# A change to a kernel

A Trainium2 kernel in Tile for eight cores. Each change is traced through the code before it is run; then its result is given, and at the end why.

## The inputs

From the reference program:

~~~python
kernel_name = 'mk_adj_preln_d2_adj_128_77babb'
~~~

The reference program's inputs, by name, type and shape, before any split over the cores:

~~~text
x: bfloat16 [8, 2048, 128]
adj: bfloat16 [2048, 2048]
L0_gnn_Theta1: bfloat16 [640, 128]
L0_gnn_bias: bfloat16 [128]
L1_gnn_w: bfloat16 [128, 128]
L1_gnn_a_src: bfloat16 [128]
L1_gnn_a_dst: bfloat16 [128]
~~~

## The kernel

This version passes the check below.

~~~python
from concourse import mybir, bass, libnrt
A = mybir.AluOpType
AF = mybir.ActivationFunctionType
BF = mybir.dt.bfloat16
F32 = mybir.dt.float32
E = mybir.EngineType
NB = 16
EPS = 1e-5
SAFE = 13.0
def input_shard_spec():
    return {"x": (("core_a", "core_b", "hbm"), None, None)}
def route(arm, dst_rank):
    lg = arm.logical - arm.logical % 8 + dst_rank
    lg %= libnrt.TRN2_NUM_CORES_PER_NODE
    pd = libnrt.logical_to_physical_core_id(lg, arm.node_id_4, trn_type="TRN2")
    ps = arm.pa.phys
    pa = libnrt.PhysicalAddress.from_phys(pd)
    assert pd // 8 == ps // 8
    return pa, libnrt.get_dma_mask_from_physical(ps, pd)
def arrivals(arm, dst_rank):
    n = 0
    base = arm.logical - arm.logical % 8
    pd = libnrt.logical_to_physical_core_id((base + dst_rank) % 128, arm.node_id_4, trn_type="TRN2")
    for r in range(1, 8):
        ps = libnrt.logical_to_physical_core_id((base + r) % 128, arm.node_id_4, trn_type="TRN2")
        n += libnrt.get_dma_mask_from_physical(ps, pd).bit_count()
    return n
def kernel(tc, ins, outs):
    nc = tc.nc
    x, adj = ins["x"], ins["adj"]
    out = outs[0]
    pid = nc.partition_id()
    def rows(ap):
        return ap.rearrange("(c p t) f -> p c t f", c=4, t=4)
    groups = [list(range(8))]
    with tc.sbuf_pool(name="sb", bufs=1) as sb, tc.sbuf_pool(name="wk", bufs=3) as wk, \
            tc.psum_pool(name="pp", bufs=2) as pp:
        xs = sb.tile([128, NB, 128], BF, name="xs")
        adjs = sb.tile([128, NB, 2048], BF, name="adjs")
        a = [adjs[:, k, :] for k in range(NB)]
        a2 = [adjs[:, 2 * k:2 * k + 2, :].rearrange("p a b -> p (a b)") for k in range(NB // 2)]
        th = sb.tile([128, 5, 128], BF, name="th")
        wext = sb.tile([128, 129], BF, name="wext")
        bias = sb.tile([128, 128], BF, name="bias")
        nc.vector.memset(bias[:], 0.0)
        biasb = sb.tile([128, 128], BF, name="biasb")
        one0 = sb.tile([128, 128], BF, name="one0")
        nc.vector.memset(one0[:], 0.0)
        nc.vector.memset(one0[0:1, :], 1.0)
        zer = sb.tile([128, 512], BF, name="zer")
        nc.vector.memset(zer[:], 0.0)
        asd = sb.tile([128, 2, 128], BF, name="asd")
        for c in range(4):
            nc.sync.dma_start(out=xs[:, 4 * c:4 * c + 4, :], in_=rows(x[0])[:, c])
        av = rows(adj)
        for k in range(NB):
            if k < NB - 1:
                nc.sync.dma_start(out=a[k], in_=av[:, k // 4, k % 4])
            else:
                for q in range(4):
                    nc.sync.dma_start(out=a[k][:, 512 * q:512 * q + 512], in_=av[:, k // 4, k % 4, 512 * q:512 * q + 512])
            if k == 2:
                nc.sync.dma_start(out=bias[0:1, :], in_=ins["L0_gnn_bias"].rearrange("(a f) -> a f", a=1))
                nc.sync.dma_start(out=th[:], in_=ins["L0_gnn_Theta1"].rearrange("(m f) o -> f m o", m=5))
        nc.sync.dma_start(out=wext[:, 0:128], in_=ins["L1_gnn_w"][:, :])
        nc.sync.dma_start(out=asd[:, 0, :], in_=ins["L1_gnn_a_src"].rearrange("(a f) -> a f", a=1).to_broadcast([128, 128]))
        nc.sync.dma_start(out=asd[:, 1, :], in_=ins["L1_gnn_a_dst"].rearrange("(a f) -> a f", a=1).to_broadcast([128, 128]))
        evt = sb.tile([128, 8, 512], BF, name="evt")
        idn = sb.tile([128, 128], BF, name="idn")
        nc.gpsimd.memset(idn[:], 0.0)
        nc.gpsimd.affine_select(out=idn[:], in_=idn[:], pattern=[[-1, 128]], compare_op=A.not_equal,
                                fill=1.0, base=0, channel_multiplier=1)
        mone = sb.tile([128, 1], F32, name="mone")
        nc.gpsimd.memset(mone[:], -1.0)
        epst = sb.tile([128, 1], F32, name="epst")
        nc.gpsimd.memset(epst[:], EPS)
        def layernorm(src, dst, nd):
            n = src.shape[1]
            st = wk.tile([128, 4, 6], F32, name="st")
            mv = wk.tile([128, 4, 2], F32, name="mv")
            for t in range(n):
                nc.vector.bn_stats(st[:, t, :], src[:, t, :])
                nc.vector.bn_aggr(mv[:, t, :], st[:, t, :])
            rs = wk.tile([128, 4], F32, name="rs")
            nc.scalar.activation(rs[:, 0:n], mv[:, 0:n, 1], AF.Ln, bias=epst[:])
            nc.scalar.activation(rs[:, 0:n], rs[:, 0:n], AF.Exp, scale=-0.5)
            if nd < n:
                nm = wk.tile([128, 4], F32, name="nm")
                nc.vector.scalar_tensor_tensor(nm[:, nd:n], mv[:, nd:n, 0], -1.0, rs[:, nd:n], A.mult, A.mult)
            if nd:
                tmp = wk.tile([128, 4, 128], BF, name="lnt", bufs=1)
                for t in range(nd):
                    nc.vector.tensor_scalar(tmp[:, t, :], src[:, t, :], mv[:, t, 0:1], rs[:, t:t + 1], A.subtract, A.mult)
                nc.vector.tensor_scalar(dst[:, 0:nd, :], tmp[:, 0:nd, :], 0.0, None, A.max)
            for t in range(nd, n):
                nc.scalar.activation(dst[:, t, :], src[:, t, :], AF.Relu, bias=nm[:, t:t + 1], scale=rs[:, t:t + 1])
        nc.scalar.preload_act_table_set("natural_log_exp_and_others")
        h0 = [sb.tile([128, 4, 128], BF, name=f"h0_{c}") for c in range(4)]
        h0T = [sb.tile([128, 8, 128], BF, name=f"h0T_{c}") for c in range(2)]
        with tc.manual_schedule(engines={mybir.EngineType.Activation}):
            for c in range(4):
                layernorm(xs[:, 4 * c:4 * c + 4, :], h0[c][:], 4 if c == 0 else 2)
        t24 = wk.tile([128, 128], F32, name="t24", bufs=1)
        nc.vector.tensor_tensor(t24[:], th[:, 2, :], th[:, 4, :], A.add)
        thA = sb.tile([128, 128], BF, name="thA")
        nc.vector.tensor_tensor(thA[:], th[:, 0, :], t24[:], A.subtract)
        thB = sb.tile([128, 128], BF, name="thB")
        nc.vector.tensor_tensor(thB[:], th[:, 1, :], th[:, 3, :], A.add)
        thC = sb.tile([128, 128], BF, name="thC")
        nc.vector.tensor_scalar(thC[:], t24[:], 2.0, None, A.mult)
        mB = [sb.tile([128, 4, NB, 128], BF, name=f"mB{jc}") for jc in range(4)]
        wv = [a[k].rearrange("p (c q t) -> p c t q", c=4, t=4) for k in range(NB)]
        p1T = [sb.tile([128, 512], BF, name=f"p1T{c}") for c in range(4)]
        p1v = [p1T[c][:].rearrange("p (q t) -> p t q", t=4) for c in range(4)]
        xb = sb.tile([128, NB, 128], BF, name="xb")
        with tc.psum_pool(name="p1", bufs=1) as p1:
            acc = [p1.tile([128, 512], F32, name=f"acc{q}") for q in range(4)]
            for w in range(10):
                nc.tensor.matmul(acc[w % 4][:], lhsT=zer[:, 0:128], rhs=zer[:], start=True, stop=True)
            ms = tc.manual_schedule(engines={E.PE, E.DVE, E.Activation, E.Pool})
            Z = h0
            pz = [None] * 4
            def zB(c):
                pz[c] = pp.tile([128, 4, 128], F32, name=f"pz{c}", tag="pz" if c < 2 else "pt")
                for t in range(4):
                    nc.tensor.matmul(pz[c][:, t, :], lhsT=h0T[c // 2][:, 4 * (c % 2) + t, :], rhs=thB[:], start=(t == 0), stop=False,
                                     skip_group_check=True)
            mo = sb.tile([128, 4, 8, 128], BF, name="mo")
            par, sub = pid % 2, pid // 2
            def maskT(g):
                pt = pp.tile([128, 4, 2, 128], BF, name="pt")
                for m in range(2):
                    own = adjs[:, bass.ds(4 * g + 2 * m + par, 1), :].rearrange("p a (c q t) -> p c t (a q)", c=4, t=4)
                    for jc in range(4):
                        nc.tensor.transpose(pt[:, jc, m, :], own[:, jc, bass.ds(sub, 1), :].rearrange("p a q -> p (a q)"), idn[:])
                nc.vector.tensor_scalar(mo[:, :, 2 * g:2 * g + 2, :], pt[:], 0.0, None, A.is_gt)
            for k in range(NB):
                if k == NB - 1:
                    ms.__enter__()
                for q in range(4):
                    nc.tensor.matmul(acc[q][:], lhsT=h0[k // 4][:, k % 4, :], rhs=a[k][:, 512 * q:512 * q + 512],
                                     start=(k == 0), stop=(k == NB - 1))
                if k in (3, 7, 11):
                    maskT(k // 4)
                if k in (4, 5):
                    h = k - 4
                    pt = pp.tile([128, 8, 128], BF, name="pt")
                    for j in range(8):
                        nc.tensor.transpose(pt[:, j, :], h0[2 * h + j // 4][:, j % 4, :], idn[:])
                    nc.scalar.copy(h0T[h][:], pt[:])
                if k == 5:
                    px = pp.tile([128, 128], F32, name="pb", tag="pz")
                    nc.tensor.matmul(px[:], lhsT=one0[:], rhs=bias[:], start=True, stop=True)
                    nc.vector.tensor_copy(biasb[:], px[:])
                if k in (6, 7, 8, 9):
                    c = k - 6
                    px = pp.tile([128, 4, 128], F32, name="px", tag="pz")
                    for t in range(4):
                        nc.tensor.matmul(px[:, t, :], lhsT=h0T[c // 2][:, 4 * (c % 2) + t, :], rhs=thA[:], start=(t == 0), stop=True,
                                         skip_group_check=True)
                    for t in range(4):
                        nc.vector.tensor_tensor(xb[:, 4 * c + t, :], px[:, t, :], biasb[:], A.add)
                if k in (10, 11, 12, 13):
                    zB(k - 10)
            def zC(c, ev):
                for t in range(4):
                    nc.tensor.matmul(pz[c][:, t, :], lhsT=p1v[c][:, t, :], rhs=thC[:], start=False, stop=True,
                                     skip_group_check=True)
                if ev:
                    ev(Z[c][:], pz[c][:])
                else:
                    nc.vector.tensor_copy(Z[c][:, 0:2, :], pz[c][:, 0:2, :])
                    nc.scalar.copy(Z[c][:, 2:4, :], pz[c][:, 2:4, :])
            cc_cm = tc.collective(replica_groups=groups, shared_outs=[m[:] for m in mB], sems=4)
            cc = cc_cm.__enter__()
            def bcast(jc):
                cc.remote_dma_broadcast_einops(mB[jc][:].rearrange("p j (h m) f -> p (j h) (m f)", h=2),
                                               mo[:, jc].rearrange("p a b -> p (a b)"),
                                               remote_sem=cc.sems[jc], repeat="R p f -> S p R f")
            nc.vector.tensor_copy(p1T[0][:], acc[0][:])
            nc.scalar.copy(p1T[1][:], acc[1][:])
            nc.vector.tensor_copy(p1T[2][:], acc[2][:])
            nc.scalar.copy(p1T[3][:, 0:256], acc[3][:, 0:256])
            zC(0, nc.scalar.copy)
            nc.vector.tensor_copy(p1T[3][:, 256:512], acc[3][:, 256:512])
            zC(1, nc.vector.tensor_copy)
            zC(2, nc.scalar.copy)
            zC(3, None)
        wa = sb.tile([128, 2], F32, name="wa")
        wsb = sb.tile([128, 128], BF, name="wsb")
        wsq = sb.tile([128, 4], BF, name="wsq")
        safe = sb.tile([128, 1], F32, name="safe")
        unsafe = sb.tile([128, 1], mybir.dt.int32, name="unsafe")
        flag = []
        def avec():
            for q in range(2):
                tmp = wk.tile([128, 128], F32, name="wtmp", bufs=1)
                nc.vector.tensor_tensor(tmp[:], wext[:, 0:128], asd[:, q, :], A.mult)
                nc.vector.reduce_sum(wa[:, q:q + 1], tmp[:], axis=mybir.AxisListType.X)
            nc.vector.memset(wsb[:], 1.0)
            nc.vector.tensor_tensor(wsq[:, 0:2], wa[:], wa[:], A.mult)
        def guard():
            pf = pp.tile([128, 2], F32, name="pf", tag="pt")
            nc.tensor.matmul(pf[:], lhsT=wsb[:], rhs=wsq[:, 0:2], start=True, stop=True)
            nc.vector.reduce_sum(safe[:], pf[:], axis=mybir.AxisListType.X)
            nc.vector.tensor_scalar(safe[:], safe[:], SAFE, None, A.is_le)
            nc.vector.tensor_scalar(unsafe[:], safe[:], -1.0, 1.0, A.mult, A.add)
            nc.vector.tensor_scalar(wa[:], wa[:], safe[:], None, A.mult)
            nc.vector.tensor_scalar(wext[:, 0:128], wext[:, 0:128], safe[:], None, A.mult)
            nc.vector.tensor_copy(wext[:, 128:129], wa[:, 1:2])
            nc.vector.tensor_scalar(wsb[:], wsb[:], wa[:, 0:1], None, A.mult)
        x1all = sb.tile([128, NB, 128], F32, name="x1")
        x1 = [x1all[:, 4 * c:4 * c + 4, :] for c in range(4)]
        hh = [sb.tile([128, 4, 129], BF, name=f"hh{c}") for c in range(4)]
        dq = [sb.tile([128, 4], F32, name=f"dq{c}") for c in range(4)]
        dv = [sb.tile([128, 4], F32, name=f"dv{c}") for c in range(4)]
        r = sb.tile([128, 4, 512], BF, name="r")
        h2T = [p1T[c][:].rearrange("p (a b) -> p a b", a=4) for c in range(4)]
        pzs, lns, sd = {}, {}, {}
        order = [[(u, k) for u in range(2) for k in range(17)],
                 [(u, k) for ks in (range(12), range(12, 17)) for u in range(2) for k in ks]]
        def hop2(g, lo, hi):
            c, h = g // 2, g % 2
            if lo == 0:
                pzs[g] = pp.tile([128, 2, 128], F32, name="pz")
            for n, (u, k) in list(enumerate(order[g == 0]))[lo:hi]:
                t = 2 * h + u
                o = pzs[g][:, u, :]
                if k < NB:
                    nc.tensor.matmul(o, lhsT=wv[k][:, c, t, :], rhs=Z[k // 4][:, k % 4, :], start=(n == 0), stop=False, skip_group_check=True)
                else:
                    nc.tensor.matmul(o, lhsT=idn[:], rhs=xb[:, 4 * c + t, :], start=False, stop=True, skip_group_check=True)
        def xv(g):
            return x1[g // 2][:, 2 * (g % 2):2 * (g % 2) + 2, :]
        def post1(g):
            nc.vector.scalar_tensor_tensor(xv(g), pzs[g][:], 0.0, xs[:, 2 * g:2 * g + 2, :], A.max, A.add)
            st = wk.tile([128, 4, 6], F32, name="st")
            mv = wk.tile([128, 4, 2], F32, name="mv")
            for t in range(2):
                nc.vector.bn_stats(st[:, t, :], xv(g)[:, t, :])
            for t in range(2):
                nc.vector.bn_aggr(mv[:, t, :], st[:, t, :])
            rs = wk.tile([128, 4], F32, name="rs")
            lns[g] = mv, rs
        def post1b(g):
            mv, rs = lns[g]
            nc.scalar.activation(rs[:, 0:2], mv[:, 0:2, 1], AF.Ln, bias=epst[:])
            nc.scalar.activation(rs[:, 0:2], rs[:, 0:2], AF.Exp, scale=-0.5)
        def post2(g):
            mv, rs = lns[g]
            nm = wk.tile([128, 4], F32, name="nm")
            nc.vector.scalar_tensor_tensor(nm[:, 0:2], mv[:, 0:2, 0], -1.0, rs[:, 0:2], A.mult, A.mult)
            h2 = wk.tile([128, 2, 128], BF, name="h2", bufs=3)
            for t in range(2):
                nc.scalar.activation(h2[:, t, :], xv(g)[:, t, :], AF.Relu, bias=nm[:, t:t + 1], scale=rs[:, t:t + 1])
            lns[g] = h2
        def post3(g):
            c, h = g // 2, g % 2
            pt = pp.tile([128, 2, 128], BF, name="pt")
            for t in range(2):
                nc.tensor.transpose(pt[:, t, :], lns[g][:, t, :], idn[:])
            nc.scalar.copy(h2T[c][:, 2 * h:2 * h + 2, :], pt[:])
        def post4(g, between=None):
            c, h = g // 2, g % 2
            b = slice(2 * h, 2 * h + 2)
            ps = pp.tile([128, 258], F32, name="ps", tag="pt")
            for t in range(2):
                nc.tensor.matmul(ps[:, 256 + t:257 + t], lhsT=h2T[c][:, 2 * h + t, :], rhs=wext[:, 128:129], start=True, stop=True)
            nc.tensor.matmul(ps[:, 0:256], lhsT=wsb[:], rhs=h2T[c][:, b, :].rearrange("p a b -> p (a b)"), start=True, stop=True)
            if between:
                between()
            ph = pp.tile([128, 2, 128], F32, name="ph", tag="pt")
            for t in range(2):
                nc.tensor.matmul(ph[:, t, :], lhsT=h2T[c][:, 2 * h + t, :], rhs=wext[:, 0:128], start=True, stop=True)
            nc.scalar.activation(dq[c][:, b], ps[:, 256:258], AF.Exp, scale=0.8)
            nc.scalar.activation(r[:, c].rearrange("p (h m q) -> p m h q", h=2, m=2)[:, h], ps[:, 0:256].rearrange("p (h q) -> p h q", h=2),
                                 AF.Exp, scale=0.8)
            nc.scalar.activation(dv[c][:, b], ps[:, 256:258], AF.Exp, scale=0.2)
            sd[g] = ph
        def post5(g, act=False):
            c, h = g // 2, g % 2
            for t in range(2):
                o, v = hh[c][:, 2 * h + t, 0:128], dv[c][:, 2 * h + t:2 * h + t + 1]
                if act or t == 1:
                    nc.scalar.activation(o, sd[g][:, t, :], AF.Copy, scale=v)
                else:
                    nc.vector.tensor_scalar(o, sd[g][:, t, :], v, None, A.mult)
            nc.scalar.copy(hh[c][:, 2 * h:2 * h + 2, 128], dv[c][:, 2 * h:2 * h + 2])
        spare = [evt[:].rearrange("p a b -> p (a b)")]
        def ts(jc, ics, b0=0, b1=4, h=None):
            ni = len(ics)
            if h is None:
                if ni == 2:
                    tt = spare.pop()
                else:
                    tt = wk.tile([128, 2048], BF, name="tt", bufs=3)[:]
                tt = tt[:, 0:2048 * ni].rearrange("p (n j f) -> p n j f", n=ni, j=4)
                h = {"tt": tt}
                for n, ic in enumerate(ics):
                    h[ic] = (mB[jc][:].rearrange("p j (h c m) f -> p c j h (m f)", h=2, c=4)[:, ic],
                             tt[:, n].rearrange("p j (h f) -> p j h f", h=2))
            for t in range(b0, b1):
                nc.vector.tensor_scalar(h["tt"][:, :, t, :], r[:, ics[0]:ics[-1] + 1, :], dq[jc][:, t:t + 1], 1.0, A.mult, A.max)
            return h
        zed = {}
        def zs(jc, ics, b0=0, b1=4, h=None):
            h = ts(jc, ics, 0, 0) if h is None else h
            for t in range(b0, b1):
                nc.scalar.activation(h["tt"][:, :, t, :], r[:, ics[0]:ics[-1] + 1, :],
                                     AF.Relu, scale=dq[jc][:, t:t + 1], bias=mone[:])
            for ic in ics:
                zed[jc, ic] = h[ic][1]
            return h
        def tm(h, ic, eng=None, b=slice(0, 4), z=False, i=slice(0, 256)):
            m, w = h[ic][0][:, b, :, i], h[ic][1][:, b, :, i]
            (eng or nc.vector).tensor_tensor(w if z else m, m, w, A.mult)
        def P(jc, jb, ic, ib):
            return mB[jc][:, jb, 8 * (ib % 2) + 2 * ic + ib // 2, :]
        pg = {}
        done = {}
        def gat(ic, jcs, p2, half=(0, 1)):
            if ic not in pg:
                pool, tag = [(p2, "pg0"), (p2, "pg1"), (pp, "pz"), (pp, "pt")][ic]
                pg[ic] = [pool.tile([128, 2, 129], F32, name=f"pg{ic}_{h}", tag=tag) for h in range(2)]
                done[ic] = [0, 0]
            for jc in jcs:
                jc, z = jc if isinstance(jc, tuple) else (jc, False)
                for h in half:
                    done[ic][h] += 1
                for jb in range(4):
                    for t in range(4):
                        if t // 2 in half:
                            n = done[ic][t // 2]
                            nc.tensor.matmul(pg[ic][t // 2][:, t % 2, :], lhsT=zed[jc, ic][:, jb, t % 2, 128 * (t // 2):128 * (t // 2) + 128] if z else P(jc, jb, ic, t),
                                             rhs=hh[jc][:, jb, :], start=(n == 1 and jb == 0 and t % 2 == 0),
                                             stop=(n == (4, 4, 5, 6)[ic] and jb == 3), skip_group_check=True)
        res = {}
        tmps, rcs = {}, {}
        def fin1(ic, hs=None):
            if ic not in tmps:
                tmps[ic] = wk.tile([128, 4, 128], F32, name="fint", bufs=1)
                rcs[ic] = wk.tile([128, 4], F32, name="rc")
            rc = rcs[ic]
            for h in range(2) if hs is None else [hs]:
                nc.vector.reciprocal(rc[:, 2 * h:2 * h + 2], pg[ic][h][:, :, 128])
                for t in range(2):
                    b = 2 * h + t
                    nc.scalar.activation(tmps[ic][:, b, :], pg[ic][h][:, t, 0:128], AF.Copy, scale=rc[:, b:b + 1])
        def slow():
            wide = a2
            d, e = [wide[k].bitcast(F32) for k in range(2)]
            ng, ar = wide[2][:, 0:2048], wide[2][:, 2048:4096]
            hs = wide[3][:, 0:2048].rearrange("p (k f) -> p k f", f=128)
            pe = wide[3][:, 2048:4096]
            pT = wide[4][:, 0:2048].rearrange("p (k f) -> p k f", f=128)
            w0, wr, ones = [wide[4][:, 2048 + 128 * n:2176 + 128 * n] for n in range(3)]
            aa = wide[4][:, 2432:2688].rearrange("p (q f) -> p q f", q=2)
            ws = wide[4][:, 2688:2689]
            v2 = wide[4][:, 2816:4096].bitcast(F32)
            tmp, wv2, sc, mx = v2[:, 0:128], v2[:, 128:130], v2[:, 130:130 + NB], v2[:, 150:152]
            nc.sync.dma_start(out=w0, in_=ins["L1_gnn_w"][:, :])
            for q, n in enumerate(["L1_gnn_a_src", "L1_gnn_a_dst"]):
                nc.sync.dma_start(out=aa[:, q, :], in_=ins[n].rearrange("(a f) -> a f", a=1).to_broadcast([128, 128]))
                nc.vector.tensor_tensor(tmp, w0, aa[:, q, :], A.mult)
                nc.vector.reduce_sum(wv2[:, q:q + 1], tmp, axis=mybir.AxisListType.X)
            nc.vector.tensor_copy(ws, wv2[:, 0:1])
            nc.vector.memset(ones, 1.0)
            nc.vector.tensor_scalar(wr, ones, wv2[:, 1:2], None, A.mult)
            for c in range(4):
                p = pp.tile([128, 4, 128], F32, name="pd", tag="pt")
                nc.tensor.matmul(p[:].rearrange("p a b -> p (a b)"), lhsT=wr, rhs=h2T[c][:, :, :].rearrange("p a b -> p (a b)"), start=True, stop=True)
                nc.vector.tensor_copy(d.rearrange("p (c q t) -> p c t q", c=4, t=4)[:, c], p[:])
                p = pp.tile([128, 4, 128], F32, name="pd", tag="pt")
                for t in range(4):
                    nc.tensor.matmul(p[:, t, :], lhsT=h2T[c][:, t, :], rhs=w0, start=True, stop=True)
                nc.vector.tensor_copy(hs[:, 4 * c:4 * c + 4, :], p[:])
            pv = pe.rearrange("p (c q t) -> p c t q", c=4, t=4)
            p = pp.tile([128, NB], F32, name="pc", tag="pt")
            for k in range(NB):
                nc.tensor.matmul(p[:, k:k + 1], lhsT=h2T[k // 4][:, k % 4, :], rhs=ws, start=(k == 0), stop=True, skip_group_check=True)
            nc.vector.tensor_copy(sc[:, 0:NB], p[:])
            with tc.For_i(0, NB) as k:
                nc.sync.dma_start(out=ar, in_=adj.rearrange("(s t) w -> s t w", t=4)[bass.ds((k // 4) * 128, 128), bass.ds(k % 4, 1), :]
                                  .rearrange("s a w -> s (a w)"))
                nc.vector.tensor_scalar(e, d, sc[:, bass.ds(k, 1)], None, A.add)
                nc.vector.scalar_tensor_tensor(e, e, 0.2, e, A.mult, A.max)
                nc.vector.tensor_scalar(ng, ar, 0.0, -1e38, A.is_le, A.mult)
                nc.vector.tensor_tensor(e, e, ng, A.add)
                nc.vector.reduce_max(mx[:, 0:1], e, axis=mybir.AxisListType.X)
                nc.vector.tensor_scalar(mx[:, 0:1], mx[:, 0:1], -1.0, None, A.mult)
                nc.scalar.activation(pe, e, AF.Exp, bias=mx[:, 0:1])
                nc.vector.reduce_sum(mx[:, 1:2], pe, axis=mybir.AxisListType.X)
                nc.vector.reciprocal(mx[:, 1:2], mx[:, 1:2])
                for b in range(2):
                    p = pp.tile([128, 8, 128], BF, name="pq", tag="pt")
                    for j in range(8):
                        nc.tensor.transpose(p[:, j, :], pv[:, 2 * b + j // 4, j % 4, :], idn[:])
                    nc.vector.tensor_copy(pT[:, 8 * b:8 * b + 8, :], p[:])
                p = pp.tile([128, 128], F32, name="po", tag="pt")
                for j in range(NB):
                    nc.tensor.matmul(p[:], lhsT=pT[:, j, :], rhs=hs[:, j, :], start=(j == 0), stop=(j == NB - 1))
                xk = x1all[:, bass.ds(k, 1), :].rearrange("p a f -> p (a f)")
                nc.vector.scalar_tensor_tensor(xk, p[:], mx[:, 1:2], xk, A.mult, A.add)
        def fin2(ic, h=None):
            if ic not in res:
                res[ic] = wk.tile([128, 4, 128], BF, name="res", bufs=4)
            b = slice(0, 4) if h is None else slice(2 * h, 2 * h + 2)
            nc.vector.tensor_tensor(res[ic][:, b, :], tmps[ic][:, b, :], x1[ic][:, b, :], A.add)
        def fin(ic, h):
            if ic not in res:
                res[ic] = wk.tile([128, 4, 128], BF, name="res", bufs=4)
            rc = wk.tile([128, 4], F32, name="rc")
            nc.vector.reciprocal(rc[:, 0:2], pg[ic][h][:, :, 128])
            for t in range(2):
                b = 2 * h + t
                nc.vector.scalar_tensor_tensor(res[ic][:, b, :], pg[ic][h][:, t, 0:128], rc[:, t:t + 1],
                                               x1[ic][:, b, :], A.mult, A.add)
        ov = out[:, :, :].rearrange("r (c p t) f -> c r p (t f)", c=4, t=4)
        def send(ic, lo=0, hi=4, sem=None):
            sem = ex[0].sems[ic if sem is None else sem]
            lo, hi = 128 * lo, 128 * hi
            src = res[ic][:].rearrange("p a b -> p (a b)")[:, lo:hi]
            for arm in tc.SwitchCoreId([E.Pool], n=256):
                if arm.logical % 8:
                    pa, mask_ = route(arm, 0)
                    ex[0].remote_dma(ev[ic][:, arm.logical % 8, lo:hi], src, remote_sem=sem, pid=pa.pnc, routing_id=pa.rid,
                                     dma_engine_mask=mask_)
                else:
                    if ic == 0:
                        ex[0].wait_entry_barrier(synchronizes=ev)
                    ex[0].wait_inc(sem, arrivals(arm, 0), acquire=[ev[ic][:, 1:8, lo:hi]])
            nc.sync.dma_start(out=ov[ic][0][:, lo:hi], in_=src, cond=pid == 0)
            nc.sync.dma_start(out=ov[ic][1:8, :, lo:hi].rearrange("r p f -> p r f"), in_=ev[ic][:, 1:8, lo:hi], cond=pid == 0)
        ex = []
        ev = [v.rearrange("p (r f) -> p r f", r=8) for v in a2[0:3]] + [evt[:]]
        with tc.psum_pool(name="p2", bufs=2) as p2:
            PL = nc.gpsimd
            hop2(0, 0, 12)
            maskT(3)
            for jc in range(4):
                bcast(jc)
            avec()
            hop2(0, 12, 34)
            H = {}
            def tsq(key, jc, ics, j0, j1):
                for t in range(j0, j1):
                    def f(t=t):
                        H[key] = ts(jc, ics, t, t + 1, H.get(key))
                    yield f
            def arrive(jc):
                return 0, 0, lambda: cc.wait_inc(cc.sems[jc], 16, acquire=[mB[jc][:]])
            queue = [(.26, 1, f) for f in tsq("00", 0, [0], 0, 4)]
            queue += [arrive(0), (0, 1, lambda: tm(H["00"], 0, PL))]
            queue += [(.26, 2, f) for f in tsq("10", 1, [0], 0, 2)]
            queue += [arrive(1), (0, 2, lambda: tm(H["10"], 0, PL, slice(0, 2)))]
            queue += [(.26, 3, f) for f in tsq("10", 1, [0], 2, 4)]
            queue += [(0, 3, lambda: tm(H["10"], 0, PL, slice(2, 4)))]
            queue += [(.26, 3, f) for f in tsq("01", 0, [1], 0, 4)]
            queue += [(0, 3, lambda: tm(H["01"], 1, PL))]
            queue += [(.26, 3, f) for f in tsq("11", 1, [1], 0, 4)]
            queue += [(0, 3, lambda: tm(H["11"], 1, PL, slice(2, 4))), (.57, 3, lambda: tm(H["11"], 1, b=slice(0, 2)))]
            queue += [(.4, 4, f) for f in tsq("2", 2, [0, 1], 0, 2)]
            queue += [(.4, 5, f) for f in tsq("2", 2, [0, 1], 2, 4)]
            queue += [arrive(2), (0, 5, lambda: tm(H["2"], 1, PL))]
            queue += [(.57, 5, lambda b=b: tm(H["2"], 0, b=slice(b, b + 2))) for b in (0, 2)]
            def work(budget, half):
                while queue and queue[0][1] <= half and budget >= queue[0][0] - .05:
                    c, _, f = queue.pop(0)
                    f()
                    budget -= c
            for g in range(7):
                post1(g)
                if g > 0:
                    work(.9 if g < 6 else .6, g - 2)
                    hop2(g + 1, 0, 10)
                    if g == 2:
                        flag.append(nc.values_load(unsafe[0:1, 0:1], min_val=0, max_val=1))
                    post3(g - 1)
                    post1b(g)
                    hop2(g + 1, 10, 20)
                    post4(g - 1)
                    post2(g)
                    work(.35, g - 2)
                    post5(g - 1)
                    hop2(g + 1, 20, 34)
                    if g < 6:
                        work(.6, g - 1)
                else:
                    post1b(g)
                    post2(g)
                    hop2(g + 1, 0, 34)
                    guard()
            post1(7)
            work(.6, 5)
            spare[:0] = a2[3:]
            gat(0, [0], p2)
            post3(6)
            post1b(7)
            gat(0, [1], p2, (0,))
            post4(6)
            post2(7)
            gat(2, [0], p2)
            post3(7)
            gat(0, [1], p2, (1,))
            work(9, 5)
            post4(7, lambda: gat(1, [0], p2, (0,)))
            gat(1, [0], p2, (1,))
            cc.wait_inc(cc.sems[3], 16, acquire=[mB[3][:]])
            post5(6, True)
            post5(7, True)
            gat(0, [2], p2)
            gat(1, [1], p2)
            T3 = ts(3, [0, 1])
            T0 = zs(0, [2, 3])
            tm(T3, 0)
            gat(0, [3], p2)
            tm(T3, 1)
            T1 = ts(1, [2, 3])
            with tc.If(flag[0], preferred_fallthrough_block=True):
                slow()
            fin1(0)
            tm(T1, 2)
            fin2(0)
            tm(T0, 2, PL, slice(0, 2), z=True)
            cc_cm.__exit__(None, None, None)
            cc_cm = tc.collective(replica_groups=groups, shared_outs=ev, sems=6)
            ex.append(cc_cm.__enter__())
            tm(T0, 2, PL, slice(2, 4), z=True)
            gat(1, [2, 3], p2)
            send(0)
            T2 = zs(2, [3])
            T5 = ts(2, [2])
            tm(T0, 3, PL, slice(0, 2), z=True)
            fin1(1)
            gat(3, [0, 2], p2)
            tm(T0, 3, b=slice(2, 4), z=True)
            fin2(1)
            T4 = ts(3, [2, 3])
            tm(T4, 2)
            tm(T5, 2)
            send(1)
            tm(T1, 3, PL, slice(0, 2))
            tm(T1, 3, PL, slice(2, 4))
            gat(2, [1, (0, True)], p2)
            gat(3, [(0, True)], p2, (0,))
            gat(2, [3], p2)
            gat(3, [(0, True)], p2, (1,))
            gat(2, [2], p2, (0,))
            gat(2, [2], p2, (1,))
            tm(T4, 3)
            fin1(2, 0)
            tm(T2, 3, i=slice(0, 128), z=True)
            fin2(2, 0)
            send(2, 0, 2)
            gat(3, [3], p2)
            fin1(2, 1)
            tm(T2, 3, i=slice(128, 256), z=True)
            fin2(2, 1)
            send(2, 2, 4, 5)
            gat(3, [1, (2, True)], p2, (0,))
            gat(3, [1, (2, True)], p2, (1,))
            fin(3, 0)
            send(3, 0, 2)
            fin(3, 1)
            send(3, 2, 4, 4)
        ms.__exit__(None, None, None)
        cc_cm.__exit__(None, None, None)
~~~

## The check

Each version is built for the chip and then run in the instruction-level simulator with its race detector on. The run must end, and the outputs must be finite and agree with the reference within bounds. A version can fail by a data race, a semaphore race, a deadlock, NaN or inf, wrong values, a read of memory that it has not written, or a refusal by the build. The simulator fills memory that was never written with NaN and refuses most reads of bytes that still belong to an earlier tile. Tile gives a tile its slot at its first write; tiles of one tag take their slots in the order in which the code first writes them, while other ready work may be reordered; a deadlock over slots is found when the kernel is built.

## Change 1, to the kernel above

~~~diff
--- before.py
+++ after.py
@@ -287,7 +287,7 @@
                     nc.vector.tensor_scalar(o, sd[g][:, t, :], v, None, A.mult)
             nc.scalar.copy(hh[c][:, 2 * h:2 * h + 2, 128], dv[c][:, 2 * h:2 * h + 2])
         spare = [evt[:].rearrange("p a b -> p (a b)")]
-        def ts(jc, ics, b0=0, b1=4, h=None):
+        def ts(jc, ics, b0=0, b1=4, h=None, n=None):
             ni = len(ics)
             if h is None:
                 if ni == 2:
@@ -299,8 +299,9 @@
                 for n, ic in enumerate(ics):
                     h[ic] = (mB[jc][:].rearrange("p j (h c m) f -> p c j h (m f)", h=2, c=4)[:, ic],
                              tt[:, n].rearrange("p j (h f) -> p j h f", h=2))
+            n = slice(0, ni) if n is None else slice(n, n + 1)
             for t in range(b0, b1):
-                nc.vector.tensor_scalar(h["tt"][:, :, t, :], r[:, ics[0]:ics[-1] + 1, :], dq[jc][:, t:t + 1], 1.0, A.mult, A.max)
+                nc.vector.tensor_scalar(h["tt"][:, n, t, :], r[:, ics[0]:ics[-1] + 1, :][:, n], dq[jc][:, t:t + 1], 1.0, A.mult, A.max)
             return h
         zed = {}
         def zs(jc, ics, b0=0, b1=4, h=None):
@@ -528,37 +529,38 @@
             tm(T0, 2, PL, slice(2, 4), z=True)
             gat(1, [2, 3], p2)
             send(0)
-            T2 = zs(2, [3])
+            T2 = zs(2, [3], 0, 2)
             T5 = ts(2, [2])
             tm(T0, 3, PL, slice(0, 2), z=True)
             fin1(1)
+            zs(2, [3], 2, 4, T2)
+            tm(T0, 3, b=slice(2, 4), z=True)
             gat(3, [0, 2], p2)
-            tm(T0, 3, b=slice(2, 4), z=True)
+            tm(T5, 2)
+            T4 = ts(3, [2, 3], n=0)
+            tm(T4, 2)
             fin2(1)
-            T4 = ts(3, [2, 3])
-            tm(T4, 2)
-            tm(T5, 2)
+            ts(3, [2, 3], h=T4, n=1)
+            tm(T4, 3)
             send(1)
             tm(T1, 3, PL, slice(0, 2))
             tm(T1, 3, PL, slice(2, 4))
             gat(2, [1, (0, True)], p2)
-            gat(3, [(0, True)], p2, (0,))
-            gat(2, [3], p2)
-            gat(3, [(0, True)], p2, (1,))
-            gat(2, [2], p2, (0,))
-            gat(2, [2], p2, (1,))
-            tm(T4, 3)
+            gat(3, [(0, True)], p2)
+            gat(2, [2], p2)
+            gat(2, [3], p2, (0,))
+            gat(2, [3], p2, (1,))
             fin1(2, 0)
             tm(T2, 3, i=slice(0, 128), z=True)
             fin2(2, 0)
             send(2, 0, 2)
-            gat(3, [3], p2)
+            gat(3, [1], p2)
             fin1(2, 1)
             tm(T2, 3, i=slice(128, 256), z=True)
             fin2(2, 1)
             send(2, 2, 4, 5)
-            gat(3, [1, (2, True)], p2, (0,))
-            gat(3, [1, (2, True)], p2, (1,))
+            gat(3, [3, (2, True)], p2, (0,))
+            gat(3, [3, (2, True)], p2, (1,))
             fin(3, 0)
             send(3, 0, 2)
             fin(3, 1)
~~~

### Trace

1. The diff, hunk by hunk.
   - `ts` gains a parameter `n=None`.
   - `ts` gains `n = slice(0, ni) if n is None else slice(n, n + 1)` after the `if h is None` block. Its `tensor_scalar` now writes `h["tt"][:, n, t, :]` and reads `r[...][:, n]`.
   - `T2 = zs(2, [3])` is split into blocks 0..1 and 2..3, the second after `fin1(1)`.
   - `tm(T0, 3, b=slice(2, 4), z=True)` moves ahead of `gat(3, [0, 2], p2)`, and `tm(T5, 2)` moves up.
   - `T4` is built with `n=0`, then `ts(3, [2, 3], h=T4, n=1)`. `tm(T4, 3)` moves up.
   - The last `gat` calls for ic 2 and ic 3 change order (PSUM tags `pz`, `pt`). No semaphore changes.

2. Shapes of the new operands. For `ni == 2`, `tt` is viewed as [128, 2, 4, 512]. With a one-wide slice, the output is [128, 1, 512] and `r[:, ics[0]:ics[-1] + 1, :][:, n]` is [128, 1, 512]. With `slice(0, 2)` both are [128, 2, 512]. The scalar `dq[jc][:, t:t + 1]` is [128, 1] fp32 in SBUF on VectorE, unchanged. The operands are legal.

3. Which value does `n` hold when the new line runs? The block above it contains `for n, ic in enumerate(ics):`. That is a plain loop inside `ts`, so it rebinds the parameter `n`.
   - First call with `ics=[0]`: the loop leaves n = 0, so the slice is 0:1. Since `ni` is 1, this covers the whole tile.
   - Call with `h` given and `n=None`: the loop is skipped, n stays None, and the slice is 0:2. This is complete.
   - Call with `h=None` and two ics: the loop leaves n = 1, so the slice is 1:2 whether the caller passed nothing or `n=0`. Plane 0 is not written by that call.
   The question is which calls are of the last kind.

4. First such call, in queue order. `tsq("2", 2, [0, 1], 0, 2)` gives f(t=0), which runs `H["2"] = ts(2, [0, 1], 0, 1, None)`. `ni == 2`, so `spare.pop()` is taken. `spare` starts as `[evt view]`, and `spare[:0] = a2[3:]` inserts in front, so the last element is evt in either case.
   - t=0 writes `tt[:, 1:2, 0, :]` only, elements 2048..2559 of evt.
   - t=1, 2, 3 come with `h` given and write both planes.
   At the end plane 0, block 0, which is elements 0..511 of evt and `evt[:, 0, :]`, has no write from this key.

5. Does another line write `evt[:, 0, :]` earlier? `evt` is allocated with `evt = sb.tile([128, 8, 512], BF, name="evt")` and has no memset and no DMA into it. The other use is `ev[3] = evt[:]`, which receives remote data at indices 1..7 in `send(3, ...)`, at the very end. No earlier `ni == 2` tile took it, as step 4 shows it is the first pop. `sb` has bufs=1 and evt has its own tag, so no earlier tile's contents stand behind it. The bytes are never written.

6. Who reads them? The queue has `(.57, 5, lambda b=b: tm(H["2"], 0, b=slice(b, b + 2)))` for b = 0 and 2. With b=0, `w = h[0][1][:, 0:2, :, 0:256]`, which is plane 0, blocks 0 and 1. The instruction is `nc.vector.tensor_tensor(m, m, w, A.mult)`. Block 0 of `w` is exactly evt elements 0..511 on all 128 partitions. It runs at the latest in `work(9, 5)`, since its half tag is 5, so the read happens on every schedule, on every core and without any condition. The Pool `tm(H["2"], 1, PL)` just before reads plane 1, which is complete. Memory never written holds NaN in the simulator.

7. The remaining two-ic first calls.
   - `T3 = ts(3, [0, 1])` pops a2[7]. One call covers t=0..3, but only plane 1, so plane 0 keeps adjacency bytes from the loads. `tm(T3, 0)` would multiply by finite but wrong numbers.
   - `T0 = zs(0, [2, 3])` calls `ts(jc, ics, 0, 0)`, no trips, and the activation writes the full `h["tt"][:, :, t, :]`. This one is complete.
   - `T1 = ts(1, [2, 3])` pops a2[5] with the same half-written plane, read by `tm(T1, 2)`.
   - `T4 = ts(3, [2, 3], n=0)` pops a2[4] and writes plane 1 instead of 0. The later `n=1` call, with `h` given, writes plane 1 again, so `tm(T4, 2)` reads old adjacency bytes.
   These give wrong values, all after step 6 in the code.

8. The split of T2. `zs(2, [3], 0, 2)` allocates a `tt` tile of tag "tt" (bufs=3) and writes blocks 0, 1. `zs(2, [3], 2, 4, T2)` writes blocks 2, 3 of the same tile. T2 is read by `tm(T2, 3, ...)` much later, so all four blocks are written by then. The order of first writes in the tag stays "00", "10", "01", "11", T2, T5. T2 reuses "10"'s slot and T5 reuses "01"'s, whose last reads precede. No slot cycle appears.

9. The `gat` order. Counts for ic 2 are jc 0, 1, (0, True), 2, 3, which is 5 and matches the constant 5. Counts for ic 3 are 0, 2, (0, True), 1, 3, (2, True), which is 6 and matches. Each half is counted by its own `done` entry, so `stop` falls on the last call of each half. `gat(2, [2])` follows `tm(T5, 2)`, and `gat(2, [3])` follows `tm(T4, 2)`. `gat(3, [1])` follows both Pool `tm(T1, 3, ...)` lines, and `gat(3, [3, ...])` follows `tm(T4, 3)`. The order of the matmul calls is sound.

10. Weighing. The reordering holds up. The loop variable that overwrites `n` is the fault. It is met first at key "2", where a VectorE multiply reads `evt[:, 0, :]`, which nothing wrote. That is certain on every schedule and stands before the stale planes of T3, T1 and T4, which would give finite wrong values. The forecast is a failure by reading memory never written.

Verdict before the run: it reads memory that it has not written, or goes out of bounds (chance of passing: 3 in 100).

### Result

The version read memory that it had not written, or went out of bounds.

~~~text
concourse.bass_interp.WorkerFailure: Worker process crashed during simulation: 3 (exit code 1), 4 (exit code 1), 5 (exit code 1), 6 (exit code 1), 7 (exit code 1), 8 (exit code 1)
Worker 3 raised RuntimeError: Attempt to read data for sbuf tensor evt_151 (id: 15) accessed memory that's partially uninitialized
(The other workers' errors are in this exception's `raised`, and on stderr.)
~~~

## Trying a fix

Steps 3 to 6 found this fault. The message's sbuf tensor `evt_151` is `evt`: key "2" pops it, `for n, ic in enumerate(ics):` leaves n at 1, and plane 0 of block 0 stays unwritten until `tm(H["2"], 0, ...)` reads it. The loop needs its own variable, which also mends T3, T1 and T4.

~~~diff
--- before.py
+++ after.py
@@ -297,7 +297,7 @@
                 tt = tt[:, 0:2048 * ni].rearrange("p (n j f) -> p n j f", n=ni, j=4)
                 h = {"tt": tt}
-                for n, ic in enumerate(ics):
+                for m, ic in enumerate(ics):
                     h[ic] = (mB[jc][:].rearrange("p j (h c m) f -> p c j h (m f)", h=2, c=4)[:, ic],
-                             tt[:, n].rearrange("p j (h f) -> p j h f", h=2))
+                             tt[:, m].rearrange("p j (h f) -> p j h f", h=2))
             n = slice(0, ni) if n is None else slice(n, n + 1)
             for t in range(b0, b1):
~~~

With the loop on `m`, `n` keeps the caller's value: None writes both planes, 0 and 1 write one each, so every plane is written before its multiply. No name `m` is used elsewhere in `ts`. Slots, semaphores and `gat` counts stay as traced. The remaining risk is a second fault in the reordered tail, which the early crash would have hidden; that risk looks small. Chance of passing: 88 in 100.

The patched version passed the check.

The run confirms that the rebound `n` was the only fault the check could find in change 1, on the simulator and not on a chip. The patch cures it and gives up none of the change: the split of T2, the two calls for T4 and the new `gat` order all stay. They passed together; no run tested one alone. Renaming the parameter of `ts`, at its definition, its test and the T4 calls, would serve too.

## Why change 1 failed

The deciding rule is Python name binding: a `for` target inside a function rebinds a parameter of the same name, and the last value stays after the loop. It is read off the code of `ts`. Before the change the loop's `n` did no harm, because `h["tt"][:, :, t, :]` did not use it.

A chip would be harmed: that plane-0 block never receives its weights, so the masks would be multiplied by whatever SBUF held (not run).

The trace in hindsight. The forecast was right. Steps 3 to 6 decided it.

One statement is too broad. Step 3 says of a call with `h` given and `n=None` that "the slice is 0:2". For one-ic keys such as "00", `ni` is 1 and the slice is 0:1; it covers the whole tile either way.

The result settles that the unwritten evt read stops the run. The stale planes of T3, T1 and T4 in step 7 follow from the same line; the run stopped before showing them. The patched version has none of them, because `n` stays None for T3 and T1, and T4's calls with `n=0` and `n=1` each write their own plane. The counts in steps 8 and 9 recount correctly, and the pass agrees with them.

To carry over. When a change adds a parameter to a helper, check whether a loop inside the helper rebinds that name before its use, and run the helper by hand for each kind of call, including callers that do not pass it.
